# A change to a kernel

A Trainium2 kernel in raw Bass. Each change is traced through the code before it is run; then its result is given, and at the end why.

## The inputs

From the reference program:

~~~python
kernel_name = 'mk_seq_postln_d4_jaxref_r8_9b6edc'
~~~

The reference program's inputs, by name, type and shape:

~~~text
L0_attn_hidden_states: float32 [2, 512, 512]
L0_attn_w_qkv: float32 [768, 512]
L0_attn_b_qkv: float32 [768]
L0_attn_w_dense: float32 [512, 512]
L0_attn_b_dense: float32 [512]
L0_ffn_Wq: float32 [64, 512]
L0_ffn_Wr: float32 [48, 64]
L0_ffn_aux_keys: float32 [128, 64]
L0_ffn_aux_values: float32 [128, 512]
L0_ffn_Wvd: float32 [32, 512]
L0_ffn_Wvu: float32 [512, 32]
L0_ffn_Wu1: float32 [128, 512]
L0_ffn_bu1: float32 [128]
L0_ffn_Wu2: float32 [1, 128]
L0_ffn_bu2: float32 [1]
L0_ffn_gate_w1: float32 []
L0_ffn_gate_bias: float32 []
L0_ffn_log_rel: float32 [128]
L1_attn_Wq: float32 [4096, 512]
L1_attn_Wk: float32 [1024, 512]
L1_attn_Wv: float32 [1024, 512]
L1_attn_Wo: float32 [512, 4096]
L1_ffn_Wg: float32 [1376, 512]
L1_ffn_Wu: float32 [1376, 512]
L1_ffn_Wd: float32 [512, 1376]
L1_ffn_ag: float32 [1376]
L1_ffn_au: float32 [1376]
L1_ffn_ad: float32 [512]
L2_attn_Wq: float32 [512, 512]
L2_attn_bq: float32 [512]
L2_attn_Wk: float32 [512, 512]
L2_attn_bk: float32 [512]
L2_attn_Wv: float32 [512, 512]
L2_attn_bv: float32 [512]
L2_attn_Wo: float32 [512, 512]
L2_attn_bo: float32 [512]
L2_ffn_gate_w: float32 [8, 512]
L2_ffn_base_w: float32 [512, 512]
L2_ffn_base_b: float32 [512]
L2_ffn_lora_A: float32 [8, 16, 512]
L2_ffn_lora_B: float32 [8, 512, 16]
L3_attn_wq: float32 [512, 512]
L3_attn_wk: float32 [512, 128]
L3_attn_wv: float32 [512, 128]
L3_attn_wo: float32 [512, 512]
L3_ffn_w1q: float32 [1376, 128]
L3_ffn_a1: float32 [2, 512]
L3_ffn_b1: float32 [1376, 2]
L3_ffn_w3q: float32 [1376, 128]
L3_ffn_a3: float32 [2, 512]
L3_ffn_b3: float32 [1376, 2]
L3_ffn_w2q: float32 [512, 344]
L3_ffn_a2: float32 [2, 1376]
L3_ffn_b2: float32 [512, 2]
~~~

## The kernel

This version passes the check below. Parts that the changes do not touch are left out, as marked.

~~~python
from contextlib import ExitStack
import numpy as np
import concourse.bass as bass
from concourse import mybir
F32 = mybir.dt.float32
BF16 = mybir.dt.bfloat16
F32R = mybir.dt.float32r
U32 = mybir.dt.uint32
ALU = mybir.AluOpType
ACT = mybir.ActivationFunctionType
AX = mybir.AxisListType
P = 128
NB = 2
T = 512
NT = T // P
D = 512
NC = D // P
# ... lines 18 to 27 left out
L1H, L1KV, L1D, GQ = 32, 8, 128, 4
M1 = 11
# ... lines 30 to 32 left out
    def __init__(self, sem, name, per=0):
        self.sem, self.name, self.per, self.total = sem, name, per, 0
    def at(self, n):
        return Signal.batch * self.per + n
# ... lines 37 to 47 left out
        self.whole, self.sem, self.before = whole, whole.sem, before
    def at(self, n):
        return self.before + n
class Steps:
    def __init__(self, eng, sig):
        self.eng, self.sig, self.n = eng, sig, 0
    def done(self, ins):
        self.n += 1
        ins.then_inc(self.sig.sem, 1)
        return self.n
    def wait(self, n=None):
        self.eng.wait_ge(self.sig.sem, self.n if n is None else n)
# ... lines 60 to 62 left out
def build(nc, d, out):
# ... lines 64 to 68 left out
    def sb(name, shape, dt=F32, where=None):
        return (where or ctx).enter_context(nc.sbuf_tensor(name, shape, dt))
    with ctx:
        PS = ctx.enter_context(nc.psum_tensor("PS", [P, 8, 512], F32))
        XBB = sb("XBB", [P, NB, NT, D])
        XTT = sb("XTT", [P, NB, NC, T])
# ... lines 75 to 83 left out
        S = sb("S", [P, 2, D])
# ... lines 85 to 117 left out
            def tensor(self, pe):
                pass
            def scalar(self, act):
                pass
# ... lines 122 to 127 left out
        class Tail(Stage):
# ... lines 129 to 145 left out
            def turn(self, pe, u, ps):
                pe.wait_ge(self.s_x.sem, self.s_x.at(u + 1))
                for c in range(NC):
                    x = pe.transpose(ps[:, c * P:(c + 1) * P], self.XB[:, u, c * P:(c + 1) * P], ident[:, :])
                x.then_inc(self.s_tp.sem, 1)
            def tensor(self, pe):
                for t in range(NT + 2):
                    if t < NT and self.y:
                        if t >= 2 and not self.banks:
                            pe.wait_ge(self.s_v.sem, self.s_v.at(t - 1))
                        self.y(pe, t, PS[:, self.y_bank(t), :]).then_inc(self.s_y.sem, 1)
                    if t >= 2 and not self.last:
                        if t >= 4:
                            pe.wait_ge(self.s_t.sem, self.s_t.at(t - 3))
                        self.turn(pe, t - 2, PS[:, self.t_bank(t), :])
# ... lines 161 to 187 left out
            def finish(self, dve, u):
                dve.wait_ge(self.s_r.sem, self.s_r.at(u + 1))
                src = S[:, u % 2, :] if self.y or self.y_done else self.XB[:, u, :]
                dve.tensor_scalar(self.XB[:, u, :], src, mv[:, u % 2, 0:1], rstd[:, u % 2, :],
                                  ALU.subtract, ALU.mult).then_inc(self.s_x.sem, 1)
# ... lines 193 to 208 left out
            def take(self, act, t, ps):
                act.wait_ge(self.s_tp.sem, self.s_tp.at(t + 1))
                act.copy(self.XT[:, :, t * P:(t + 1) * P], ps.rearrange("p (c q) -> p c q", c=NC))\
                   .then_inc(self.s_t.sem, 1)
            def scalar(self, act):
                for t in range(0 if self.last else NT):
                    self.take(act, t, PS[:, self.t_bank(t), :])
        L1 = ExitStack()
# ... lines 217 to 225 stand in the diff
        qT = sb("qT", [P, 3, T], F32, L1)
        RA = sb("RA", [P, 2, T], F32, L1)
        RB = sb("RB", [P, 2, T], F32, L1)
        PR = sb("PR", [P, 2, SCOLS], F32, L1)
        PRT = sb("PRT", [P, 2, NT, T], F32, L1)
        OTH = sb("OTH", [P, GQ, T], F32R, L1)
        OTL = sb("OTL", [P, GQ, T], F32R, L1)
        NX = sb("NX", [P, 2, NT], F32, L1)
        SM = sb("SM", [P, 2, NT], F32, L1)
        RCP = sb("RCP", [P, 2, NT], F32, L1)
        Wo1H = sb("Wo1H", [P, GQ, D], F32R, L1)
        Wo1L = sb("Wo1L", [P, GQ, D], F32R, L1)
        L1.close()
# ... lines 239 to 266 left out
        AUX = 6
# ... lines 268 to 272 left out
        class Attention16(Stage):
            def __init__(self, W, Wo, nkv, scale, loaded, cols=None, vbias=None, rope=False, bo=None,
                         bias_loaded=None):
                self.W, self.Wo, self.scale, self.loaded, self.bias_loaded = W, Wo, scale, loaded, bias_loaded
                self.nkv, self.rep, self.wide = nkv, NH // nkv, nkv == NH
                self.cols, self.vbias, self.rope, self.bo = cols, vbias, rope, bo
                self.slots = 24 if self.wide else 32
                self.VA = V_all if self.wide else V_few
                one = [(0, "k", 0), (0, "q", 0), (0, "k", 1), (0, "q", 1), (0, "k", 2), (0, "q", 2), (0, "k", 3),
# ... lines 282 to 288 stand in the diff
                self.out_step = 11 if self.wide else 10
                M, V = len(self.chunks), NB * NT if self.wide else NB
                events = dict(
                    ones_loaded=16, proj_psum=M, v_psum=V, v_ready=V,
                    pads_ready=2, turned=M if rope else 0, rotated=M if rope else 0, hi_ready=M, rest_ready=M,
                    mid_ready=M, lo_ready=M, rows0_loaded=96 * len(range(0, M, 3)),
                    rows1_loaded=96 * len(range(1, M, 3)), rows2_loaded=96 * len(range(2, M, 3)),
# ... lines 296 to 298 left out
                    biased=NB * NT if bo is not None else 0)
                self.on = {k: s16[k].claim(n) for k, n in events.items()}
                self.on["taken"] = self.on["turned" if rope else "rest_ready"]
                self.tails = [Tail(b, self.y_tile, banks=True, biased=self.on["biased"] if bo is not None else None)
# ... lines 303 to 317 left out
            def bias(self, m, p=slice(0, P)):
# ... lines 319 to 321 left out
            def bank(self, m):
                return self.banks[m] if m < self.each else AUX
            def project(self, pe, m, c):
                on = self.on
                b, kind, i = self.chunks[m]
                at = P * i + (D if kind == "k" else 0)
                if c == 0 and m >= 6 and self.bank(m) == AUX:
                    pe.wait_ge(*self.aux)
                if c == 0 and m < 8 and self.wide and m in (4, 5):
# ... lines 331 to 336 stand in the diff
                        pe.wait_ge(S_xT[b].sem, 16)
                x = pe.matmul(PS[:, self.bank(m), :], self.W[:, c, at:at + P], XTT[:, b, c, :],
                              start=(c == 0), stop=(c == NC - 1))
                if c == NC - 1:
                    x.then_inc(s16["proj_psum"].sem, 1)
                    if self.bank(m) == AUX:
                        self.aux = on["taken"].sem, on["taken"].at(m + 1)
            def project_v(self, pe, b, t, c):
                on, n = self.on, self.nkv * HD
                at = D + n
                bank = AUX if b else 4 + t if self.wide else 7
                if b and c == 0 and (self.wide or t == 0):
                    pe.wait_ge(*self.aux)
                ps = PS[:, bank, :] if self.wide else PS[:, bank, t * P:(t + 1) * P]
                x = pe.matmul(ps, XTT[:, b, c, t * P:(t + 1) * P], self.W[:, c, at:at + n],
                              start=(c == 0), stop=(c == NC - 1))
                if c == NC - 1 and (self.wide or t == NT - 1):
                    x.then_inc(s16["v_psum"].sem, 1)
                    if bank == AUX:
                        self.aux = on["v_ready"].sem, on["v_ready"].at(NT * b + t + 1 if self.wide else b + 1)
            def scores(self, pe, G, a):
# ... lines 358 to 361 left out
                elif self.wide:
                    pe.wait_ge(on["taken"].sem, on["taken"].at(2 * u + 2))
                else:
                    pe.wait_ge(on["taken"].sem, on["taken"].at(u + 2))
# ... lines 366 to 389 left out
            def scoresT(self, pe, s, k):
# ... lines 391 to 393 left out
                elif self.wide:
                    pe.wait_ge(on["taken"].sem, on["taken"].at(n + 5))
                elif n == 0:
                    pe.wait_ge(on["taken"].sem, on["taken"].at(4))
# ... lines 398 to 413 left out
            def pv(self, pe, G, part):
                on, b = self.on, G // GROUPS
                if part == 0 and G == 0:
                    pe.wait_ge(on["pads_ready"].sem, on["pads_ready"].at(2))
                    if self.wide:
                        pe.wait_ge(on["taken"].sem, on["taken"].at(8))
# ... lines 420 to 453 left out
            def aside(self, pe, s, k):
                if self.wide and s == 0:
                    if k < 4:
                        self.project(pe, 6, k)
                    elif 5 <= k < 9:
                        self.project(pe, 7, k - 5)
                first = 1 if self.wide else 6
                if s in self.late and first <= k < first + NC:
                    self.project(pe, self.late[s], k - first)
# ... lines 463 to 470 left out
                if 0 <= t < NT and k >= 7:
                    for c in ((0,), (1,), (2, 3))[k - 7]:
                        if c == 0:
                            pe.wait_ge(*self.aux)
                        x = self.out_part(pe, 0, t, c, AUX)
# ... lines 476 to 478 left out
            def turn_first(self, pe, t):
                pe.wait_ge(*self.aux)
                self.tails[0].turn(pe, t, PS[:, AUX, :])
                self.aux = self.tails[0].s_t.sem, self.tails[0].s_t.at(t + 1)
# ... lines 483 to 489 stand in the diff
                    for t in range(NT):
                        for c in range(NC):
                            self.project_v(pe, 0, t, c)
                    for c in range(NC):
                        self.project(pe, 3, c)
                for G in range(2):
                    for a in range(6):
# ... lines 497 to 499 left out
                        if not self.wide:
                            if G == 0 and 1 <= a <= 4:
                                self.project(pe, 4, a - 1)
                        elif G == 0:
                            self.project_v(pe, 0, a // 2, 2 * (a % 2))
                            self.project_v(pe, 0, a // 2, 2 * (a % 2) + 1)
                        elif a < 2:
                            self.project_v(pe, 0, 3, 2 * a)
                            self.project_v(pe, 0, 3, 2 * a + 1)
                        else:
                            self.project(pe, 4 + (a - 2) // 2, 2 * (a % 2))
                            self.project(pe, 4 + (a - 2) // 2, 2 * (a % 2) + 1)
# ... lines 512 to 548 left out
            def take(self, dve, m):
                on, ps = self.on, PS[:, self.bank(m), :]
                if self.rope:
                    dve.wait_ge(on["rotated"].sem, on["rotated"].at(m + 1))
                dve.wait_ge(on["hi_ready"].sem, on["hi_ready"].at(m + 1))
                if m >= 2:
                    dve.wait_ge(on["lo_ready"].sem, on["lo_ready"].at(m - 1))
                if self.rope:
                    x = dve.tensor_tensor(REST[:, m % 2, :], ROT[:, m % 2, :], HI[:, m % 3, :], ALU.subtract)
                elif self.cols is None:
                    x = dve.tensor_tensor(REST[:, m % 2, :], ps, HI[:, m % 3, :], ALU.subtract)
                else:
                    x = dve.scalar_tensor_tensor(REST[:, m % 2, :], ps, self.bias(m), HI[:, m % 3, :],
                                                 ALU.add, ALU.subtract)
                x.then_inc(s16["rest_ready"].sem, 1)
            def turn(self, dve, m):
                on, ps = self.on, PS[:, self.bank(m), :]
                dve.wait_ge(on["proj_psum"].sem, on["proj_psum"].at(m + 1))
                if m >= 2:
                    dve.wait_ge(on["rotated"].sem, on["rotated"].at(m - 1))
                lo, hi = slice(0, 64), slice(64, P)
                dve.scalar_tensor_tensor(ROT_A[:, m % 2, :], ps, self.bias(m), rope_cos, ALU.add, ALU.mult)
                dve.scalar_tensor_tensor(ROT_B[lo, m % 2, :], ps[hi], self.bias(m, hi), rope_sin[hi],
                                         ALU.add, ALU.mult)
                dve.scalar_tensor_tensor(ROT_B[hi, m % 2, :], ps[lo], self.bias(m, lo), rope_sin[lo],
                                         ALU.add, ALU.mult).then_inc(s16["turned"].sem, 1)
            def take_v(self, dve, b, t):
# ... lines 576 to 578 left out
                bank = AUX if b else 4 + t if self.wide else 7
# ... lines 580 to 691 left out
            def low(self, pool, m):
                on = self.on
                pool.wait_ge(on["mid_ready"].sem, on["mid_ready"].at(m + 1))
                pool.tensor_tensor(LOW[:, m % 3, :], REST[:, m % 2, :], MID[:, m % 3, :], ALU.subtract)\
                    .then_inc(s16["lo_ready"].sem, 1)
            def split_max(self, pool, G):
# ... lines 698 to 704 left out
                pool.tensor_tensor(NMR[:, :], nm, n3[:, 0, :], ALU.subtract).then_inc(s16["max_step"].sem, 1)
# ... lines 706 to 769 left out
            def high(self, act, m):
                on = self.on
                if self.rope:
                    act.wait_ge(on["rotated"].sem, on["rotated"].at(m + 1))
                else:
                    act.wait_ge(on["proj_psum"].sem, on["proj_psum"].at(m + 1))
                if m >= 3:
                    act.wait_ge(*self.rows(m - 3))
                if self.rope:
                    x = act.copy(HI[:, m % 3, :], ROT[:, m % 2, :])
                elif self.cols is None:
                    x = act.copy(HI[:, m % 3, :], PS[:, self.bank(m), :])
                else:
                    x = act.activation(HI[:, m % 3, :], PS[:, self.bank(m), :], ACT.Identity, bias=self.bias(m))
                x.then_inc(s16["hi_ready"].sem, 1)
            def middle(self, act, m):
                on = self.on
                act.wait_ge(on["rest_ready"].sem, on["rest_ready"].at(m + 1))
                act.copy(MID[:, m % 3, :], REST[:, m % 2, :]).then_inc(s16["mid_ready"].sem, 1)
# ... lines 789 to 804 left out
            def take_ctx(self, act, C, bank):
# ... lines 806 to 811 left out
                act.copy(XTT[:, b, c, :], PS[:, bank, :]).then_inc(s16["ctxT_ready"].sem, 1)
            def take_out(self, act, G):
                on = self.on
                act.wait_ge(on["pv_ready"].sem, on["pv_ready"].at(3 * G + 3))
                act.copy(OT[:, :], PS[:, 7, :]).then_inc(s16["outT_ready"].sem, 1)
# ... lines 817 to 903 left out
            def sync(self, sp, prefetch):
# ... lines 905 to 916 left out
                for G in range(1, NB * GROUPS):
                    self.load_max(sp, G)
                    if self.wide and G in (2, 3):
                        self.load_rows(sp, 4 + G)
                    if G - self.lag in self.late:
                        self.load_rows(sp, self.late[G - self.lag])
# ... lines 923 to 928 stand in the diff
        G = sb("G", [64, 2 * P], F32, F0)
        AVT = sb("AVT", [32, P], F32, F0)
        PT0 = sb("PT0", [P, D], F32, F0)
        RS = sb("RS", [P, NB, NT, 2 * P], F32, F0)
        MRP = sb("MRP", [P, NB, NT, P], F32, F0)
        M8 = sb("M8", [P, NT, 8], F32, F0)
        EX = sb("EX", [P, NB, NT, P], F32, F0)
        W0T = sb("W0T", [P, NB, T], F32, F0)
        GA = sb("GA", [P, 12, NB * NT], F32, F0)
        F0.close()
# ... lines 939 to 954 left out
        class Ffn0(Stage):
            b = 0
            def __init__(self):
                one = Tail(0, self.y_tile, times=2.0)
# ... lines 959 to 967 left out
            def tensor(self, pe):
# ... lines 969 to 1002 left out
                for n in range(NB * NT + 2):
# ... lines 1004 to 1012 left out
                    if n >= 2:
                        b, t = divmod(n - 2, NT)
                        if t >= 2:
                            pe.wait_ge(self.tails[b].s_t.sem, self.tails[b].s_t.at(t - 1))
# ... lines 1017 to 1026 left out
            def scalar(self, act):
# ... lines 1028 to 1044 left out
                for b in range(NB):
                    act.wait_ge(f0["wT_psum"].sem, b + 1)
                    act.copy(W0T[:, b, :], PS[:, 3, :]).then_inc(f0["wT_ready"].sem, 1)
                for b in range(NB):
                    for t in range(NT):
                        self.tails[b].take(act, t, self.x_bank(b, t))
                    if b == 0:
                        act.wait_ge(self.tails[0].s_t.sem, self.tails[0].s_t.at(NT))
# ... lines 1053 to 1130 left out
        NG, NU = 8, 16
        s1 = {k: sig("l1_" + k) for k in (
            "a_loaded b_loaded wo_loaded a_hi a_lo b_hi b_lo wo_hi wo_lo proj read rope v_psum v_ready scores negmax "
# ... lines 1134 to 1138 left out
        Wo1 = WB[:, 3072:5120].rearrange("p (h n) -> p h n", h=GQ)
        XH = [XHa, XHb]
        XL = [XLa, XLb]
        OFF = [0, 128, 384, 768]
# ... lines 1143 to 1149 stand in the diff
                if b == 0 and j in (0, 2):
                    k = "a" if j == 0 else "b"
                    pe.wait_ge(s1[k + "_hi"].sem, g + 1)
                    pe.wait_ge(s1[k + "_lo"].sem, g + 1)
                if g == 0 and j == 0:
                    pe.wait_ge(s1_xh.sem, NC * (b + 1))
                if p >= 2:
                    pe.wait_ge(s1["read"].sem, p - 1)
                w, n = (A1H, A1L) if j < 2 else (B1H, B1L), (P, 0, 0, P, 2 * P)[j]
                for c in range(NC):
                    if g == 0 and j == 0:
                        pe.wait_ge(s1_xl.sem, NC * b + c + 1)
                    pairs = ((w[0], XH[b]), (w[1], XH[b]), (w[0], XL[b]))
                    for i, (a, x) in enumerate(pairs):
                        x = pe.matmul(PS[:, p % 2, :], a[:, c, n:n + P], x[:, c, :],
                                      start=(c == 0 and i == 0), stop=(c == NC - 1 and i == 2))
                    if c == NC - 1:
                        x.then_inc(s1["proj"].sem, 1)
                    yield
            def project_v(self, pe, u):
                if u >= 2:
                    pe.wait_ge(s1["added"].sem, 4 * (u - 1))
                for t in range(NT):
                    for c in range(NC):
                        x = pe.matmul(PS[:, 7, t * P:(t + 1) * P], XTT[:, u % NB, c, t * P:(t + 1) * P],
# ... lines 1175 to 1179 left out
                    pe.wait_ge(s1["rope"].sem, 5 * u + h + 2)
# ... lines 1181 to 1211 left out
            def output(self, pe, u):
# ... lines 1213 to 1215 left out
                pe.wait_ge(s1["oT"].sem, GQ * (u + 1))
# ... lines 1217 to 1226 left out
            def tensor(self, pe):
# ... lines 1228 to 1233 left out
                for n in range(GQ * NU):
                    u, h = divmod(n, GQ)
                    ahead = 5 * u + (3, 4, 6, 7)[h]
                    q = self.project(pe, ahead) if ahead < 5 * NU else iter(())
# ... lines 1238 to 1248 left out
                    if h == 1 and u + 1 < NU:
                        for _ in self.project(pe, 5 * u + 5):
                            pass
                    if h == 2 and u + 1 < NU:
                        self.project_v(pe, u + 1)
                n = GQ * NU - 1
                for t in range(2):
                    self.tails[0].turn(pe, t, PS[:, t, :])
                for i in range(NT):
                    self.transpose_probs(pe, n, i)
                for t in range(2, NT):
                    pe.wait_ge(self.tails[0].s_t.sem, self.tails[0].s_t.at(t - 1))
# ... lines 1261 to 1266 stand in the diff
                if p >= 2:
                    dve.wait_ge(s1["rope"].sem, p - 1)
                ps, slot, c = PS[:, p % 2, :], p % 2, 2 if p % 5 == 0 else 0
                dve.tensor_tensor(RA[:, slot, :], ps, TAB[:, c, :], ALU.mult)
                dve.tensor_tensor(RB[0:64, slot, :], ps[64:128], TAB[64:128, c + 1, :], ALU.mult)
                dve.tensor_tensor(RB[64:128, slot, :], ps[0:64], TAB[0:64, c + 1, :], ALU.mult)\
                   .then_inc(s1["read"].sem, 1)
            def take_v(self, dve, u):
                dve.wait_ge(s1["v_psum"].sem, u + 1)
                if u:
                    dve.wait_ge(s1["pv"].sem, GQ * u)
                dve.tensor_copy(V1[:, :, :], PS[:, 7, :].rearrange("p (t n) -> p t n", t=NT))\
                   .then_inc(s1["v_ready"].sem, 1)
            def take_o(self, dve, n):
                h = n % GQ
# ... lines 1282 to 1284 left out
                dve.tensor_tensor(OTL[:, h, :], PS[:, 6, :], OTH[:, h, :].bitcast(F32), ALU.subtract)\
# ... lines 1286 to 1294 left out
            def vector(self, dve, st):
# ... lines 1296 to 1327 left out
                dve.wait_ge(s1["added"].sem, NT * NU)
                self.tails[1].vector(dve, st)
            def first_tail(self, dve, st, k):
                if k == 0:
                    dve.wait_ge(s1["added"].sem, NT * (NU - 1))
# ... lines 1333 to 1344 left out
            def high(self, act, g, which):
                if which == "a":
                    act.wait_ge(s1["a_loaded"].sem, 16 * (g + 1))
                    if g:
                        act.wait_ge(s1["proj"].sem, 5 * (NB * g - 1) + 2)
                    act.copy(A1H[:, :, :], A1[:, :, 0:256]).then_inc(s1["a_hi"].sem, 1)
                elif which == "b":
                    act.wait_ge(s1["b_loaded"].sem, 16 * (g + 1))
                    if g:
                        act.wait_ge(s1["proj"].sem, 5 * NB * g)
                    act.copy(B1H[:, :, :], B1).then_inc(s1["b_hi"].sem, 1)
                else:
                    act.wait_ge(s1["wo_loaded"].sem, 16 * (g + 1))
                    if g:
                        act.wait_ge(s1["y"].sem, 4 * NB * g)
                    act.copy(Wo1H[:, :, :], Wo1).then_inc(s1["wo_hi"].sem, 1)
            def x_high(self, act, b):
                for c in range(NC):
                    act.copy(XH[b][:, c, :], XTT[:, b, c, :]).then_inc(s1_xh.sem, 1)
            def x_low(self, pool, b, parts=range(NC)):
                for c in parts:
                    pool.wait_ge(s1_xh.sem, NC * b + c + 1)
                    pool.tensor_tensor(XL[b][:, c, :], XTT[:, b, c, :], XH[b][:, c, :].bitcast(F32), ALU.subtract)\
                        .then_inc(s1_xl.sem, 1)
            def parts(self, n):
                u, h = divmod(n, GQ)
# ... lines 1371 to 1374 left out
                    return g + 1, "a"
                if (b, h) == (1, 2) and g + 1 < NG:
                    return g + 1, "b"
# ... lines 1378 to 1383 stand in the diff
                        if n:
                            self.copy_pT(act, n - 1, i)
                        w, at = (NT - i) * P, OFF[NT - 1 - i]
# ... lines 1387 to 1392 left out
                for t in range(2):
                    self.tails[0].take(act, t, PS[:, t, :])
                for i in range(NT):
# ... lines 1396 to 1401 stand in the diff
                pool.wait_ge(s1["read"].sem, p + 1)
                if j == 0:
                    if u >= 2:
                        pool.wait_ge(s1["scores"].sem, 16 * (u - 1))
                    out = kT[:, u % 2, :]
                else:
                    n = GQ * u + j - 1
# ... lines 1409 to 1411 left out
                pool.tensor_tensor(out, RA[:, p % 2, :], RB[:, p % 2, :], ALU.add).then_inc(s1["rope"].sem, 1)
            def low(self, pool, g, which):
                if which == "a":
                    pool.wait_ge(s1["a_hi"].sem, g + 1)
                    pool.tensor_tensor(A1L[:, :, :], A1[:, :, 0:256], A1H[:, :, :].bitcast(F32), ALU.subtract)\
                        .then_inc(s1["a_lo"].sem, 1)
                elif which == "b":
                    pool.wait_ge(s1["b_hi"].sem, g + 1)
                    pool.tensor_tensor(B1L[:, :, :], B1, B1H[:, :, :].bitcast(F32), ALU.subtract)\
                        .then_inc(s1["b_lo"].sem, 1)
                else:
                    pool.wait_ge(s1["wo_hi"].sem, g + 1)
                    pool.tensor_tensor(Wo1L[:, :, :], Wo1, Wo1H[:, :, :].bitcast(F32), ALU.subtract)\
                        .then_inc(s1["wo_lo"].sem, 1)
            def gpsimd(self, pool):
                self.low(pool, 0, "b")
# ... lines 1428 to 1430 left out
                for n in range(GQ * NU):
                    u, h = divmod(n, GQ)
                    if self.parts(n):
                        self.low(pool, *self.parts(n))
# ... lines 1435 to 1440 left out
                    if ahead < 5 * NU:
                        self.sum(pool, ahead)
                    if h == 1 and u + 1 < NU:
                        self.sum(pool, 5 * u + 5)
# ... lines 1445 to 1450 stand in the diff
                    self.load_a(sp, g)
                    self.load_b(sp, g)
                    self.load_o(sp, g)
# ... lines 1454 to 1470 left out
        F1 = ExitStack()
        RING = 4
        HH = sb("HH", [P, 2, T], F32R, F1)
# ... lines 1474 to 1481 stand in the diff
        H1 = WB[:, 3072:4096].rearrange("p (s n) -> p s n", s=2)
        AD = WB[:, 4096:4608]
# ... lines 1484 to 1489 stand in the diff
                    ins = pe.matmul(PS[:, b, :], w, x, start=(i == 0), stop=(i == len(pairs) - 1))
            return ins
        M = NB * M1
        class Ffn1(Stage):
            b = 0
            def __init__(self):
                one = Tail(0, y_done=(f1["down"], M1), mul=AD)
# ... lines 1497 to 1503 stand in the diff
                for kind, (w, x) in enumerate(((high, XH2), (high, XL2), (low, XH2))):
                    if kind == 2:
                        pe.wait_ge(f1["w_lo"].sem, m + 1)
                    for bank, a in ((m % 2, 0), (2 + m % 2, 512)):
                        for c in range(NC):
                            if m % M1 == 0 and kind == 0 and not a:
# ... lines 1510 to 1520 stand in the diff
                        pe.wait_ge(self.tails[0].s_t.sem, self.tails[0].s_t.at(t + 1))
                    rows = slice(t * P, (t + 1) * P)
                    for i, (h, w) in enumerate(((HH, high), (HL, high), (HH, low))):
                        x = pe.matmul(PS[:, 4 + t, :], h[:, m % 2, rows], w,
# ... lines 1525 to 1531 stand in the diff
                            self.tails[0].turn(pe, t, PS[:, 4 + t, :])
                    elif m == M1 + 2:
                        for t in range(2, NT):
# ... lines 1535 to 1551 stand in the diff
                    act.wait_ge(f1["gu_psum"].sem, m + 1)
                    if m >= 2:
                        act.wait_ge(f1["h"].sem, m - 1)
                    act.activation(SG[:, m % 2, :], PS[:, m % 2, :], ACT.Silu, scale=AGU[:, 0, m % M1:m % M1 + 1])\
                       .then_inc(f1["silu"].sem, 1)
                    if m == M1 + 2:
                        for t in range(2, NT):
                            self.tails[0].take(act, t, PS[:, 4 + t, :])
                    act.wait_ge(f1["h"].sem, m + 1)
                    if m >= 2:
                        act.wait_ge(f1["down"].sem, m - 1)
                    act.copy(HH[:, m % 2, :], H1[:, m % 2, :]).then_inc(f1["h_hi"].sem, 1)
                    if m + 2 < M:
                        self.high(act, m + 2)
# ... lines 1566 to 1576 stand in the diff
                dve.scalar_tensor_tensor(H1[:, m % 2, :], PS[:, 2 + m % 2, :], AGU[:, 1, m % M1:m % M1 + 1],
                                         SG[:, m % 2, :], ALU.mult, ALU.mult).then_inc(f1["h"].sem, 1)
                dve.wait_ge(f1["h_hi"].sem, m + 1)
# ... lines 1580 to 1587 stand in the diff
                    self.hidden(dve, m)
                    if 2 <= m < 2 + NC:
                        self.split_x(dve, 1, m - 2)
                    if m == M1:
                        one.mean(dve, st, 0, PS[:, 4, :])
                        one.mean(dve, st, 1, PS[:, 5, :])
                        one.finish(dve, 0)
                    if m == M1 + 1:
                        one.finish(dve, 1)
                        one.mean(dve, st, 2, PS[:, 6, :])
                        one.mean(dve, st, 3, PS[:, 7, :])
                        one.finish(dve, 2)
# ... lines 1600 to 1614 stand in the diff
                for m in (2, 3):
                    self.load(sp, m)
                sp.dma_start(AGU[:, :, :], d["f1_agu"]).then_inc(f1["scales_loaded"].sem, 16)
                sp.dma_start(AD, d["f1_ad"].partition_broadcast(P)).then_inc(f1["scales_loaded"].sem, 16)
                sp.dma_start(b2v, d["b2v"].partition_broadcast(P)).then_inc(S_b2.sem, 16)
                sp.dma_start(bo2, d["b2o"].partition_broadcast(P)).then_inc(S_b2.sem, 16)
# ... lines 1621 to 1628 stand in the diff
        LG = sb("LG", [P, NB * NT, 8], F32, F2)
        M82 = sb("M82", [P, NB * NT, 8], F32, F2)
        I8 = sb("I8", [P, NB * NT, 8], U32, F2)
# ... lines 1632 to 1642 left out
        class Ffn2(Stage):
            b = 0
            def __init__(self):
                one = Tail(0, self.low_part, add=f2_b)
                self.tails = [one, Tail(1, self.low_part, add=f2_b, after=one)]
            def base_part(self, pe, b, t):
                for c in range(NC):
                    pe.matmul(PS[:, t, :], XTT[:, b, c, t * P:(t + 1) * P], f2_base[:, c, :], start=(c == 0), stop=False)
            def low_part(self, pe, b, t):
                return pe.matmul(PS[:, t, :], LT[:, b, t * P:(t + 1) * P], f2_B, start=False, stop=True)
            def low(self):
                return PS[:, 4:8, :].rearrange("p a (s n) -> p (a s) n", s=2)
            def x_bank(self, t):
                return PS[:, 5 + 2 * (t % 2), :]
            def tensor(self, pe):
                pe.wait_ge(S_f2.sem, 16)
                for b in range(NB):
                    for t in range(NT):
                        for c in range(NC):
                            x = pe.matmul(self.low()[:, NT * b + t, 0:136], XTT[:, b, c, t * P:(t + 1) * P],
# ... lines 1663 to 1671 left out
                one, two = self.tails
                pe.wait_ge(f2["lT_ready"].sem, 1)
                for t in range(NT):
                    self.low_part(pe, 0, t).then_inc(one.s_y.sem, 1)
                pe.wait_ge(f2["lT_ready"].sem, 2)
                for t in range(NT):
                    pe.wait_ge(one.s_v.sem, one.s_v.at(t + 1))
                    self.base_part(pe, 1, t)
                    self.low_part(pe, 1, t).then_inc(two.s_y.sem, 1)
# ... lines 1681 to 1686 stand in the diff
            def scalar(self, act):
                act.wait_ge(f2["diff"].sem, 1)
                act.activation(GW[:, 1, :], GW[:, 0, :], ACT.Exp).then_inc(f2["exp"].sem, 1)
                for b in range(NB):
                    act.wait_ge(f2["lT_psum"].sem, b + 1)
                    act.copy(LT[:, b, :], PS[:, 4 + 2 * b, :]).then_inc(f2["lT_ready"].sem, 1)
                for tail in self.tails:
                    for t in range(NT):
                        tail.take(act, t, self.x_bank(t))
# ... lines 1696 to 1698 left out
            def vector(self, dve, st):
# ... lines 1700 to 1702 left out
                st.link(dve.tensor_copy(LG[:, :, :], self.low()[:, :, P:P + 8]))
# ... lines 1704 to 1706 left out
                dve.tensor_tensor(GW[:, 0, :], M82[:, :, 1], M82[:, :, 0], ALU.subtract)\
# ... lines 1708 to 1757 left out
        class Ffn3(Stage):
            b = 0
            def __init__(self):
                one = Tail(0, self.y_tile, last=True)
# ... lines 1762 to 1773 left out
            def gate_up(self, pe, b, m):
                n = M3 * b + m
                if n >= 2:
                    pe.wait_ge(f3["h"].sem, n - 1)
                cols = slice(m * P, (m + 1) * P)
                gated(pe, m, [(f3_w1[:, cols], XS[:, b, :]), (BP[:, cols], Z[:, b, :])],
                      [(f3_w3[:, cols], XS[:, b, :]),
                       (BP[:, M3 * P + m * P:M3 * P + (m + 1) * P], Z[:, b, :])])\
                    .then_inc(f3["gu_psum"].sem, 1)
# ... lines 1783 to 1793 left out
            def tensor(self, pe):
                pe.wait_ge(S_f3.sem, 80)
                for b in range(NB):
                    for c in range(NC):
                        x = pe.matmul(PS[0:LR, 7 - 2 * b, :], f3_a13[:, c, :], XTT[:, b, c, :],
                                      start=(c == 0), stop=(c == NC - 1))
                    x.then_inc(f3["z_psum"].sem, 1)
                pe.wait_ge(f3_b_lo.sem, 2)
                for b in range(NB):
                    pe.wait_ge(f3["xs"].sem, b + 1)
                    pe.wait_ge(f3["z"].sem, b + 1)
                    for m in range(M3):
                        self.gate_up(pe, b, m)
                        if b and m in (1, 3, 5, 7):
                            self.y_tile(pe, 0, m // 2)
                    self.two_columns(pe, b)
                for t in range(NT):
                    self.y_tile(pe, 1, t)
            def scalar(self, act):
                act.wait_ge(S_f3.sem, 80)
                for k in range(2):
                    act.copy(BP[:, k * M3 * P:(k + 1) * M3 * P], f3_b[:, k * M3 * P:(k + 1) * M3 * P])\
                       .then_inc(f3_b_hi.sem, 1)
                for b in range(NB):
                    for m in range(M3):
                        n = M3 * b + m
                        act.wait_ge(f3["gu_psum"].sem, n + 1)
                        if n >= 2:
                            act.wait_ge(f3["h"].sem, n - 1)
                        act.activation(SG3[:, m % 2, :], PS[:, m % 2, :], ACT.Silu).then_inc(f3["silu"].sem, 1)
                    act.wait_ge(f3["z2_psum"].sem, b + 1)
                    if b:
                        act.wait_ge(self.tails[0].s_y.sem, self.tails[0].s_y.at(NT))
                    act.mul(Z2[:, :], PS[:, 6, :], 0.5).then_inc(f3["z2"].sem, 1)
            def narrow(self, dve, st, b):
# ... lines 1829 to 1834 left out
                low = slice(32, 64)
                dve.scalar_tensor_tensor(Z[low, b, :], PS[low, 7 - 2 * b, :], 0.5, Z[low, b, :].bitcast(F32),
                                         ALU.mult, ALU.subtract).then_inc(f3["z"].sem, 1)
# ... lines 1838 to 1846 left out
            def vector(self, dve, st):
                self.narrow(dve, st, 0)
                low = slice(64, 96)
                dve.wait_ge(f3_b_hi.sem, 1)
                dve.tensor_tensor(BP[low, 0:M3 * P], f3_b[low, 0:M3 * P],
                                  BP[low, 0:M3 * P].bitcast(F32), ALU.subtract).then_inc(f3_b_lo.sem, 1)
                one = self.tails[0]
# ... lines 1854 to 1875 left out
            def gpsimd(self, pool):
                low, up = slice(64, 96), slice(M3 * P, 2 * M3 * P)
# ... lines 1878 to 1914 left out
        def prefetch2(sp, k):
            if k == 0:
                sp.dma_start(WC[:, 0:3616], d["f2_w"]).then_inc(S_f2.sem, 16)
                sp.wait_ge(a2.on["proj_psum"].sem, a2.on["proj_psum"].at(NB * 8))
                sp.wait_ge(a2.on["v_psum"].sem, a2.on["v_psum"].at(NB * NT))
# ... lines 1920 to 1930 left out
        f1s = [Ffn1()]
        a2 = Attention16(W2, Wo2, 32, 0.25, load2, bcols[:, 5:13], b2v, False, bo2, bias_loaded=bias2)
        f2s = [Ffn2()]
        a3 = Attention16(W3, Wo3, 8, 0.25, load3)
# ... lines 1935 to 1976 left out
        def _(sp):
            def until(stage):
                sp.wait_ge(S_bar.sem, 4 * (stages.index(stage) + 1))
            sp.dma_start(XTT[:, 0], d["xT"][0]).then_inc(S_xT[0].sem, 16)
# ... lines 1981 to 1986 left out
            sp.dma_start(XTT[:, 1], d["xT"][1]).then_inc(S_xT[1].sem, 16)
# ... lines 1988 to 1992 left out
            sp.dma_start(TAB[:, :, :], d["c_rope1"]).then_inc(s1_tab.sem, 16)
            a1.sync(sp)
            sp.wait_ge(s1["v_psum"].sem, NU)
# ... lines 1996 to 2044 left out
def layout(i):
# ... lines 2046 to 2123 left out
    a2 = np.zeros((P, 12, 32), f)
# ... lines 2125 to 2142 left out
~~~

## The check

Each version is built for the chip and then run in the instruction-level simulator with its race detector on. The run must end, and the outputs must be finite and agree with the reference within bounds. A version can fail by a data race, a semaphore race, a deadlock, NaN or inf, wrong values, a read of memory that it has not written, or a refusal by the build. The simulator fills memory that was never written with NaN and refuses most reads of bytes that still belong to an earlier tile.

## Change 1, to the kernel above

~~~diff
--- before.py
+++ after.py
@@ -217,9 +217,9 @@
         XHa = sb("XHa", [P, NC, T], F32R, L1)
         A1H = sb("A1H", [P, NC, 256], F32R, L1)
         A1L = sb("A1L", [P, NC, 256], F32R, L1)
-        TAB = sb("TAB", [P, 4, T], F32, L1)
         B1H = sb("B1H", [P, NC, 384], F32R, L1)
         B1L = sb("B1L", [P, NC, 384], F32R, L1)
+        TAB = sb("TAB", [P, 4, T], F32, L1)
         XHb = sb("XHb", [P, NC, T], F32R, L1)
         kT = sb("kT", [P, 2, T], F32, L1)
         V1 = sb("V1", [P, NT, P], F32, L1)
@@ -282,7 +282,8 @@
                        (0, "q", 3)] if self.wide else [(0, "k", 0), (0, "q", 0), (0, "q", 1), (0, "q", 2), (0, "q", 3)]
                 self.chunks = one + [(1, kind, i) for _, kind, i in one]
                 self.each = len(one)
-                self.banks = (0, 1, 2, 3, 4, 5, AUX, 7) if self.wide else (0, 1, 2, 4, AUX)
+                self.banks = (0, 1, 2, 3, 4, 5, AUX, 7) if self.wide else (4, AUX, 2, 5, AUX)
+                self.begun = 0 if rope else 4 if self.wide else 2
                 self.late = {3: 8, 4: 9, 5: 10, 6: 11, 7: 12, 8: 13, 9: 14, 10: 15} if self.wide else \
                     {1: 5, 2: 6, 4: 7, 6: 8, 8: 9}
                 self.lag = 1 if self.wide else 3 if rope else 2
@@ -331,6 +332,8 @@
                     pe.wait_ge(on["v_ready"].sem, on["v_ready"].at(m - 3))
                 if c == 0 and m == 7 and self.wide:
                     pe.wait_ge(on["v_ready"].sem, on["v_ready"].at(4))
+                if c == 0 and m == 4 and not self.wide:
+                    pe.wait_ge(on["taken"].sem, on["taken"].at(2))
                 if c == 0 and m == 5 and not self.wide:
                     pe.wait_ge(*self.aux)
                     if self.rope:
@@ -483,7 +486,7 @@
             def tensor(self, pe):
                 on, last = self.on, NB * GROUPS
                 self.loaded(pe)
-                for m in range(4 if self.wide else 3):
+                for m in range(self.begun, 4 if self.wide else 3):
                     for c in range(NC):
                         self.project(pe, m, c)
                 if not self.wide:
@@ -923,6 +926,7 @@
                     if G >= 12:
                         prefetch(sp, G - 12)
         F0 = ExitStack()
+        sb("F0_gap", [P, 1024], F32, F0)
         QF = sb("QF", [64, NB, T], F32, F0)
         GEL = sb("GEL", [P, NB, T], F32, F0)
         RKT = sb("RKT", [48, P], F32, F0)
@@ -1143,7 +1147,7 @@
         class Attention1(Stage):
             b = 0
             def __init__(self):
-                self.tails = [Tail(b) for b in range(NB)]
+                self.tails = [Tail(b, banks=True) for b in range(NB)]
             def project(self, pe, p):
                 u, j = divmod(p, 5)
                 g, b = divmod(u, NB)
@@ -1261,6 +1265,7 @@
                     self.tails[0].turn(pe, t, PS[:, t % 2, :])
                 self.weighted(pe, n)
                 self.output(pe, NU - 1)
+                f1s[0].gate_up(pe, 0)
                 self.tails[1].tensor(pe)
             def rope(self, dve, p):
                 dve.wait_ge(s1["proj"].sem, p + 1)
@@ -1378,6 +1383,9 @@
             def scalar(self, act):
                 self.x_high(act, 1)
                 for n in range(GQ * NU):
+                    if n == GQ * NU - 2:
+                        act.wait_ge(s1["proj"].sem, 5 * NU)
+                        f1s[0].high(act, 0)
                     if self.parts(n):
                         self.high(act, *self.parts(n))
                     for i in range(NT):
@@ -1396,6 +1404,8 @@
                     self.copy_pT(act, GQ * NU - 1, i)
                 for t in range(2, NT):
                     self.tails[0].take(act, t, PS[:, t % 2, :])
+                act.wait_ge(self.tails[0].s_t.sem, self.tails[0].s_t.at(NT))
+                f1s[0].begin_scalar(act)
                 self.tails[1].scalar(act)
             def sum(self, pool, p):
                 u, j = divmod(p, 5)
@@ -1445,6 +1455,8 @@
                     if n >= GQ * NU - 2:
                         for t in range(2):
                             self.tails[0].root(pool, 2 * (n - (GQ * NU - 2)) + t)
+                f1s[0].low(pool, 0)
+                f1s[0].begin_gpsimd(pool)
                 self.tails[1].gpsimd(pool)
             def sync(self, sp):
                 for g in range(1, NG):
@@ -1474,8 +1486,8 @@
         HL = sb("HL", [P, 2, T], F32R, F1)
         SG = sb("SG", [P, 2, T], F32, F1)
         AGU = sb("AGU", [P, 2, M1], F32, F1)
-        XH2 = sb("XH2", [P, NB, NC, T], F32R, F1)
-        XL2 = sb("XL2", [P, NB, NC, T], F32R, F1)
+        XH2b = sb("XH2b", [P, NC, T], F32R, F1)
+        XL2b = sb("XL2b", [P, NC, T], F32R, F1)
         WH = sb("WH", [P, RING, 1536], F32R, F1)
         WL = sb("WL", [P, RING, 1536], F32R, F1)
         F1.close()
@@ -1484,6 +1496,12 @@
         f1 = {k: sig("f1_" + k) for k in (
             "scales_loaded w0 w1 w2 w3 x_hi x_lo w_hi w_lo gu_psum silu h h_hi h_lo down").split()}
         f1w = [WB[:, 0:1536], WB[:, 1536:3072], WC[:, 0:1536], WC[:, 1536:3072]]
+        flat = lambda x: x[:, :, :].rearrange("p a b -> p (a b)")
+        rows_lo = [flat(A1H)[:, 0:T], flat(A1H)[:, T:2 * T], flat(A1L)[:, 0:T], flat(A1L)[:, T:2 * T]]
+        XH2 = [[XHa[:, c, :] for c in range(NC)], [XH2b[:, c, :] for c in range(NC)]]
+        XL2 = [rows_lo, [XL2b[:, c, :] for c in range(NC)]]
+        WHs = [flat(B1H)] + [WH[:, (m - 1) % RING, :] for m in range(1, NB * M1)]
+        WLs = [flat(B1L)] + [WL[:, (m - 1) % RING, :] for m in range(1, NB * M1)]
         def gated(pe, m, gate, up):
             for b, pairs in ((m % 2, gate), (2 + m % 2, up)):
                 for i, (w, x) in enumerate(pairs):
@@ -1497,7 +1515,7 @@
                 self.tails = [one, Tail(1, y_done=(f1["down"], M), mul=AD, after=one)]
             def gate_up(self, pe, m):
                 b = m // M1
-                high, low = WH[:, m % RING, :], WL[:, m % RING, :]
+                high, low = WHs[m], WLs[m]
                 if m >= 2:
                     pe.wait_ge(f1["h"].sem, m - 1)
                 pe.wait_ge(f1["w_hi"].sem, m + 1)
@@ -1510,11 +1528,11 @@
                                 pe.wait_ge(f1["x_hi"].sem, NC * b + c + 1)
                             if m % M1 == 0 and kind == 1 and not a:
                                 pe.wait_ge(f1["x_lo"].sem, NC * b + c + 1)
-                            ins = pe.matmul(PS[:, bank, :], w[:, a + c * P:a + (c + 1) * P], x[:, b, c, :],
+                            ins = pe.matmul(PS[:, bank, :], w[:, a + c * P:a + (c + 1) * P], x[b][c],
                                             start=(kind == 0 and c == 0), stop=(kind == 2 and c == NC - 1))
                 ins.then_inc(f1["gu_psum"].sem, 1)
             def down(self, pe, m):
-                high, low = WH[:, m % RING, 1024:1536], WL[:, m % RING, 1024:1536]
+                high, low = WHs[m][:, 1024:1536], WLs[m][:, 1024:1536]
                 pe.wait_ge(f1["h_lo"].sem, m + 1)
                 for t in range(NT):
                     if m == M1:
@@ -1525,7 +1543,7 @@
                                       start=(m % M1 == 0 and i == 0), stop=(m % M1 == M1 - 1 and i == 2))
                 x.then_inc(f1["down"].sem, 1)
             def tensor(self, pe):
-                for m in range(M):
+                for m in range(1, M):
                     self.gate_up(pe, m)
                     if m == M1 + 1:
                         for t in range(2):
@@ -1535,17 +1553,23 @@
                             self.tails[0].turn(pe, t, PS[:, 4 + t, :])
                         self.down(pe, M1)
                         self.down(pe, M1 + 1)
-                    elif m:
+                    else:
                         self.down(pe, m - 1)
                 self.down(pe, M - 1)
-                self.tails[1].tensor(pe)
+                pe.wait_ge(f1["h"].sem, M)
+                a2.loaded(pe)
+                for m, t in ((0, None), (1, 0), (2, 1), (3, 2)):
+                    for c in range(NC):
+                        a2.project(pe, m, c)
+                    if t is not None:
+                        self.tails[1].turn(pe, t, PS[:, 4 + t, :])
+                self.tails[1].turn(pe, 3, PS[:, 7, :])
             def high(self, act, m):
                 act.wait_ge(f1["w%d" % (m % RING)].sem, 16 * (m // RING + 1))
-                if m >= RING:
+                if m > RING:
                     act.wait_ge(f1["down"].sem, m - RING + 1)
-                act.copy(WH[:, m % RING, :], f1w[m % RING]).then_inc(f1["w_hi"].sem, 1)
+                act.copy(WHs[m], f1w[m % RING]).then_inc(f1["w_hi"].sem, 1)
             def scalar(self, act):
-                self.high(act, 0)
                 self.high(act, 1)
                 act.wait_ge(f1["scales_loaded"].sem, 32)
                 for m in range(M):
@@ -1566,11 +1590,20 @@
                     if m == M1 + 1:
                         for t in range(2):
                             self.tails[0].take(act, t, PS[:, 4 + t, :])
-                self.tails[1].scalar(act)
+                for t in range(NT):
+                    self.tails[1].take(act, t, PS[:, 4 + t, :])
+            def begin_scalar(self, act):
+                for c in range(NC):
+                    act.copy(XH2[0][c], XTT[:, 0, c, :]).then_inc(f1["x_hi"].sem, 1)
+            def begin_gpsimd(self, pool):
+                for c in range(NC):
+                    pool.wait_ge(f1["x_hi"].sem, c + 1)
+                    pool.tensor_tensor(XL2[0][c], XTT[:, 0, c, :], XH2[0][c].bitcast(F32), ALU.subtract)\
+                        .then_inc(f1["x_lo"].sem, 1)
             def split_x(self, dve, b, c):
-                dve.tensor_copy(XH2[:, b, c, :], XTT[:, b, c, :]).then_inc(f1["x_hi"].sem, 1)
+                dve.tensor_copy(XH2[b][c], XTT[:, b, c, :]).then_inc(f1["x_hi"].sem, 1)
                 dve.wait_ge(f1["x_hi"].sem, NC * b + c + 1)
-                dve.tensor_tensor(XL2[:, b, c, :], XTT[:, b, c, :], XH2[:, b, c, :].bitcast(F32), ALU.subtract)\
+                dve.tensor_tensor(XL2[b][c], XTT[:, b, c, :], XH2[b][c].bitcast(F32), ALU.subtract)\
                    .then_inc(f1["x_lo"].sem, 1)
             def hidden(self, dve, m):
                 dve.wait_ge(f1["silu"].sem, m + 1)
@@ -1580,8 +1613,6 @@
                 dve.tensor_tensor(HL[:, m % 2, :], H1[:, m % 2, :], HH[:, m % 2, :].bitcast(F32),
                                   ALU.subtract).then_inc(f1["h_lo"].sem, 1)
             def vector(self, dve, st):
-                for c in range(NC):
-                    self.split_x(dve, 0, c)
                 dve.wait_ge(f1["scales_loaded"].sem, 32)
                 one = self.tails[0]
                 for m in range(M):
@@ -1600,15 +1631,16 @@
                         one.finish(dve, 3)
                 self.tails[1].vector(dve, st)
             def gpsimd(self, pool):
-                for m in range(M):
-                    pool.wait_ge(f1["w_hi"].sem, m + 1)
-                    w = f1w[m % RING]
-                    pool.tensor_tensor(WL[:, m % RING, :], w, WH[:, m % RING, :].bitcast(F32), ALU.subtract)\
-                        .then_inc(f1["w_lo"].sem, 1)
+                for m in range(1, M):
+                    self.low(pool, m)
                     if m in (M1 + 2, M1 + 3):
                         for t in range(2):
                             self.tails[0].root(pool, 2 * (m - M1 - 2) + t)
                 self.tails[1].gpsimd(pool)
+            def low(self, pool, m):
+                pool.wait_ge(f1["w_hi"].sem, m + 1)
+                pool.tensor_tensor(WLs[m], f1w[m % RING], WHs[m].bitcast(F32), ALU.subtract)\
+                    .then_inc(f1["w_lo"].sem, 1)
             def load(self, sp, m):
                 sp.dma_start(f1w[m % RING], d["f1_w"][m % M1]).then_inc(f1["w%d" % (m % RING)].sem, 16)
             def sync(self, sp):
@@ -1621,8 +1653,9 @@
                 for m in range(RING, M):
                     sp.wait_ge(f1["w_lo"].sem, m - RING + 1)
                     self.load(sp, m)
-                    if m in (4, 5, 6, 7):
-                        at = slice((m - 4) * 2048, (m - 3) * 2048)
+                    if m in (15, 16, 17, 18):
+                        at = slice((m - 15) * 2048, (m - 14) * 2048)
+                        sp.wait_ge(f1["gu_psum"].sem, M1)
                         sp.dma_start(WA[:, at], d["w2"][:, at]).then_inc(S_w2.sem, 16)
         F2 = ExitStack()
         LO = sb("LO", [P, NB, NT, P], F32, F2)
@@ -1681,6 +1714,10 @@
                     if t >= 2:
                         pe.wait_ge(one.s_t.sem, one.s_t.at(t - 1))
                     one.turn(pe, t, self.x_bank(t))
+                a3.loaded(pe)
+                for m in range(2):
+                    for c in range(NC):
+                        a3.project(pe, m, c)
                 for t in range(NT):
                     pe.wait_ge(*((two.s_t.sem, two.s_t.at(t - 1)) if t >= 2 else (one.s_t.sem, one.s_t.at(t + 3))))
                     two.turn(pe, t, self.x_bank(t))
~~~

### Trace

1. Hunks in order.
- L1: `TAB` moves behind `B1L`.
- Attention16: non-wide banks go from (0,1,2,4,AUX) to (4,AUX,2,5,AUX). `begun` is added, `project` gains a wait for m == 4, and `tensor` starts at `self.begun`.
- F0: a 4096-byte `F0_gap`.
- Attention1: its tails take `banks=True`. PE gains `f1s[0].gate_up(pe, 0)`, ACT gains `high(act, 0)` and `begin_scalar`, and Pool gains `low(pool, 0)` and `begin_gpsimd`.
- F1: `XH2`/`XL2` for b=0 now live in `XHa`, `A1H`, `A1L`. The m=0 weights live in `B1H`/`B1L`, and the ring index becomes (m-1)%4.
- Ffn1: its PE loop starts at 1 and its end runs a2 projections 0..3 between tail turns. The w2 loads move to m=15..18 behind `gu_psum` >= 11.
- Ffn2: PE gains `a3.loaded(pe)` and a3 projections 0 and 1 between the turns of tail one and tail two.

2. L1 bytes. `XHa` is 8 KiB (0-8), `A1H` 8-12, `A1L` 12-16, `B1H` 16-22, `B1L` 22-28 and `TAB` 28-36. `flat(A1H)` has 1024 columns, so two 512-column rows fit; `flat(B1H)` has 4·384 = 1536, matching a weight row. Do F1's tiles overlay these? What is allocated between `L1.close()` and F1 is left out. The new `gu_psum` wait before the `WA` loads (8192 columns, 32 KiB) fits `WA` lying over this range, with F0 and F1 behind it. The deciding lines are not printed, so no fault can be asserted. The same holds for when the `TAB` DMA starts.

3. Early `high(act, 0)` at n=62 waits `proj` >= 80. PE produces projection 79 at u=15, h=1, where `ahead` = 75+4 = 79, so n=61. Could PE's n=61 work need ACT's n=62 work? ACT at iteration n copies probabilities of n-1, and after the PE loop `transpose_probs(pe, 63, i)` remains, so PE at n=61 transposes 60, which ACT copies at its own n=61. No cycle shows. All 80 projections are complete before `B1H` is overwritten. `B1L` is written by Pool after `w_hi` >= 1, hence also after them.

4. `begin_scalar` writes `XHa` from `XTT[:, 0]` after `act.wait_ge(self.tails[0].s_t.sem, self.tails[0].s_t.at(NT))`. Pool writes `A1H`/`A1L` rows after `x_hi` >= c+1. PE's `gate_up(0)` waits `x_hi`, `x_lo`, `w_hi` >= 1 and `w_lo` >= 1. It writes banks 0 and 2. Bank 0's previous reader is the take of turn 2, which precedes `x_hi`. The banks of the last `output` and of `t_bank` are left out. Pool touches only SBUF in these additions, which is legal.

5. Ring. m=1..4 use slots 0..3, and m=5 reuses slot 0. `if m > RING` waits `down` >= m-3, so m=5 waits for 2, meaning down(0) and down(1) are finished; slot 0's owner was m=1. m=21 waits 18, which covers m=17, the previous owner of slot 0. Raw buffers: load m=4 waits `w_lo` >= 1, and that increment is now made by Pool in Attention1. In Ffn1, m=1 issues gate_up(1) then down(0), and the last down(21) follows the loop. All 22 gate_ups and 22 downs occur.

6. w2 load at m=15 waits `gu_psum` >= 11. Matmuls complete in program order, as the Trainium skill's TensorE page states, so all b=0 reads of `XHa`, `A1H`, `A1L` and down(0)'s reads of `B1H`/`B1L` are over. The loads cover (15-15)·2048 up to 8192, four increments of 16 as before.

7. a2 projections at the end of Ffn1 write banks 0..3 after `pe.wait_ge(f1["h"].sem, M)`, so SiLU and H1 readers are finished. They read `XTT[:, 0]`. Was it fully written? `down(M1)` runs for t=0..3 with `pe.wait_ge(self.tails[0].s_t.sem, self.tails[0].s_t.at(t + 1))`, so PE has seen `s_t` = 4 of tail 0. The turns of tail 1 go to banks 4..7 after `s_x`, and the takes read the same banks.

8. Non-wide banks. m=0..4 go to 4, 6, 2, 5, 6. m=4 reuses bank 6 after `taken` >= 2, which means m=1 was read. `scoresT` at n == 0 waits `taken` >= 4, covering m=0 in bank 4 and m=3 in bank 5. The scores wait of u+2 gives 3 at u=1, covering m=2 in bank 2. `self.aux` is set by m=1 and again by m=4, before m=5 waits on it. These close as far as printed.

9. Ffn2's new block. Banks 4 and 6 were last `lT_psum` outputs, read by ACT before `lT_ready` >= 2, on which PE has waited. So PSUM is clear. What of the moving operand? `project` for b=0 uses `XTT[:, b, c, :]`, all 512 columns. Those are written by `take`: `act.copy(self.XT[:, :, t * P:(t + 1) * P], ...).then_inc(self.s_t.sem, 1)`, one 128-column block per t.

10. PE's waits ahead of it, by hand. t=0: turn 0. t=1: turn 1. t=2: waits `one.s_t.at(1)`, turn 2 into bank 5. t=3: waits `one.s_t.at(2)`, turn 3 into bank 7. Then `a3.loaded(pe)` and the matmuls. PE has therefore observed only two takes. Columns 256..511 of `XTT[:, 0]` are written by takes 2 and 3, which themselves start only after `s_tp` of turns 2 and 3, issued just before.

11. Does something inside `project` close this? For m=0 and 1 non-wide, no branch applies: m >= 6, the wide cases, m == 4 and m == 5 are all false, and the `S_xT` wait sits under m == 5 with rope. `a3.loaded` takes `load3`; its body is left out, but by name and use it waits for weights, as `a2.loaded` does. The waits for `one.s_t.at(3)` and `at(4)` stand in the following loop, `one.s_t.at(t + 3)`, after the projections. In the earlier arrangement a3's projections ran in a3's own `tensor`, after these waits; moving them forward left them behind. The Ffn1 counterpart had its wait in `down(M1)`, and this one has none.

12. Consequence: PE reads `XTT[:, 0]` columns 256..511 while ACT writes them, with no semaphore between. The engines are independent processors and synchronise only through semaphores, as the Trainium skill's architecture page says. Old finite contents may also be read, but the missing order comes first. No certain earlier failure was found in Attention1 or Ffn1 on printed lines. The forecast is a data race on `XTT` between ACT's takes 2 and 3 of tail one and PE's a3 projections 0 and 1 in Ffn2.

Verdict before the run: it fails with a data race (chance of passing: 8 in 100).

### Result

The version failed with a data race.

~~~text
RaceCondition: Single-core race (core 0)
WRITE(XTT) without proper synchronization with prior op READ(XTT) which is PE instruction #7001, but this WRITE is only synchronized with PE instructions through #6991.
Prior Instruction I-9394 :  PE Matmult wait:S[w3_loaded]>=48 out=[dt.float32@PS_set+2048:[[4096, 128], [1, 512]]] in=[dt.float32@XTT_set:[[4096, 128], [1, 512]], dt.float32@WA_set+512:[[8192, 128], [1, 128]]] start_tensor_calc=True stop_tensor_calc=False tile_size=(128, 128) tile_position=(0, 0) 
Current Instruction I-14148 : ACT TensorCopy wait:S[tail_xt_psum_ready]>=43 out=[dt.float32@XTT_set+256:[[4096, 128], [512, 4], [1, 128]]] in=[dt.float32@PS_set+2560:[[4096, 128], [1, 512]]]  update:S[tail_xt_ready]++1
~~~

## Trying a fix

Steps 10 to 12 found it. The read, PE #7001 waiting `w3_loaded` >= 48, is a3's projection 0 into bank 4 (`PS_set+2048`). The write is tail one's take 2: bank 5 (`PS_set+2560`) into `XTT_set+256`. A wait for all four takes must precede the projections.

~~~diff
--- before.py
+++ after.py
@@ -1715,4 +1715,5 @@
                         pe.wait_ge(one.s_t.sem, one.s_t.at(t - 1))
                     one.turn(pe, t, self.x_bank(t))
+                pe.wait_ge(one.s_t.sem, one.s_t.at(NT))
                 a3.loaded(pe)
                 for m in range(2):
~~~

The four takes write all of `XTT[:, 0]` and depend only on turns that PE has already issued, so the wait orders both projections after them and cannot close a cycle. The later `one.s_t.at(t + 3)` waits become redundant. The printed a2 counterpart has this order through `down(M1)`. The remaining risk is a hidden fault in a3 with its new banks or at the stage's edge, whose lines are partly left out. Chance of passing: 84 in 100.

The patched version passed the check.

The run confirms that the wait removes the reported race and that no further checked fault follows; the patched version was not run on a chip. The patch cures the fault without excess order: each of a3's early projections reads all 512 columns. Moving the block behind tail two's turn 1, where `one.s_t.at(t + 3)` has reached 4, would also order them. No hunk was tested alone.

## Why change 1 failed

Engines synchronise only through semaphores, as the Trainium skill's architecture page says, so a turn that PE has issued says nothing about ACT's copy of it. Before the change, `one.s_t.at(t + 3)` at t=0 and 1 covered the third and fourth takes ahead of a3's projections. A chip is exposed too, with wrong values possible (not run).

The trace in hindsight. Steps 10 and 11 decided it and hold, and the message names the pair that step 12 forecast. The awaited weights semaphore agrees with step 11's guess about `a3.loaded`. Steps 2, 4 and 8 rested partly on left-out lines: the overlay of F1 on L1, the banks of the last `output`, and part of the score and auxiliary-bank code. The patched version passes the simulator with these parts unchanged, so no checked fault lies there; that settles nothing about a chip.

To carry over. When projections are moved forward into the previous stage's PE program, compare every column range they read with the copies that PE's earlier waits already cover, directly or through another engine, and look for waits left behind in a later loop.
